# A change to a kernel

A Trainium2 kernel in raw Bass. Each change is traced through the code before it is run; then its result is given, and at the end why.

## The inputs

From the reference program:

~~~python
kernel_name = 'mk_gnn_preln_d1_gnn_r8_6d69e6'
~~~

The reference program's inputs, by name, type and shape:

~~~text
x: float32 [6250, 64]
src: int32 [200000]
dst: int32 [200000]
edge_attr_8: float32 [200000, 8]
L0_gnn_pp_W1: float32 [64, 64]
L0_gnn_pp_b1: float32 [64]
L0_gnn_pp_W2: float32 [64, 64]
L0_gnn_pp_b2: float32 [64]
L0_gnn_pi_W1: float32 [128, 64]
L0_gnn_pi_b1: float32 [64]
L0_gnn_pi_W2: float32 [64, 64]
L0_gnn_pi_b2: float32 [64]
L0_gnn_pi_W3: float32 [64, 512]
L0_gnn_ii_W1: float32 [64, 64]
L0_gnn_ii_b1: float32 [64]
L0_gnn_ii_W2: float32 [64, 64]
L0_gnn_ii_b2: float32 [64]
~~~

## The kernel

This version passes the check below. Parts that the changes do not touch are left out, as marked.

~~~python
from contextlib import ExitStack
import numpy as np
import concourse.bass as bass
from concourse import mybir
def program(nc, x, src, dst, edge_attr, pp_W1, pp_b1, pp_W2, pp_b2, pi_W1, pi_b1, pi_W2, pi_b2, pi_W3,
            ii_W1, ii_b1, ii_W2, ii_b2, out, u_tab, v_tab, loc_tab):
    f32, i32, u32, bf16 = mybir.dt.float32, mybir.dt.int32, mybir.dt.uint32, mybir.dt.bfloat16
    ALU, ACT, AX = mybir.AluOpType, mybir.ActivationFunctionType, mybir.AxisListType
    N, D = x.shape
    E, NB = edge_attr.shape
    P = 128
    EPS = 1e-5
    NPP = 50
    NP = N // NPP
    PAIRS = NPP // 2
    CHUNKS = [(q, min(4, PAIRS - q)) for q in range(0, PAIRS, 4)]
    HALVES = [(q, min(2, PAIRS - q)) for q in range(0, PAIRS, 2)]
    C_STARTS = 6
    HPC = 2
    TILES = 4
    GE = P * TILES
    UN = 4
    NG = -(-E // (GE * UN)) * UN
    ITERS = NG // UN
    FULL = E // GE
    PART = (E - FULL * GE) // TILES
    RB = 4
    RQ = NG // RB
    W = 64
    BW = 512
    NBLK = -(-N // BW)
    F = NB * D
    FC = F // P
    NBT = TILES * NB
    QT = P // TILES
    AHEAD = 2
    NR = 4
    EARLY = 6
    PIECE = -(-FULL // (len(HALVES) + EARLY))
    PIECES = [(lo, min(lo + PIECE, FULL)) for lo in range(0, FULL, PIECE)]
    assert NP * NPP == N and RQ * RB == NG and RQ <= P and PART * TILES + FULL * GE == E and F == FC * P
    assert 3 * NB <= QT and 2 * D == P and 2 * W == P
    ctx = ExitStack()
    with ctx:
        def sb(name, shape, dt=f32):
            return ctx.enter_context(nc.sbuf_tensor(name, shape, dt))
        def sem(name):
            return ctx.enter_context(nc.semaphore(name))
        def sems(name, n):
            return [sem(f"{name}{i}") for i in range(n)]
        x_sb = sb("x_sb", [NP, NPP * D])
        basis = sb("basis", [P, (NG + AHEAD) * NBT])
        src_e = sb("src_e", [P, (NG + UN) * TILES], i32)
        dst_e = sb("dst_e", [P, NG * TILES])
# ... lines 55 to 67 left out
        s_bias = sb("s_bias", [P, 1])
        fast = sb("fast", [1, 1], i32)
        idx_u = sb("idx_u", [P, UN, TILES], i32)
        idx_v = sb("idx_v", [P, TILES], i32)
        u_rows = sb("u_rows", [P, UN, TILES, D])
        v_rows = sb("v_rows", [P, TILES, 3, D], bf16)
        v_win = sb("v_win", [P, UN, 2, D], bf16)
        loc_bc = sb("loc_bc", [P, UN, GE], bf16)
        hot_t = sb("hot_t", [P, 2, GE], bf16)
        hot = sb("hot", [P, UN, TILES, W])
        s_sb = sb("s_sb", [P, TILES, D])
        st_sb = sb("st_sb", [P, 4, GE])
        b_parts = sb("b_parts", [P, UN, TILES, QT], bf16)
        b_rest = sb("b_rest", [P, 2, 2 * NBT])
        bt_sb = sb("bt_sb", [P, 2, P], bf16)
        o_sb = sb("o_sb", [P, 2, FC, GE])
        tt_sb = sb("tt_sb", [P, 2, 2 * P])
        t_sb = sb("t_sb", [P, 2, TILES, D + 1])
# ... lines 86 to 106 left out
        v_rest = tt_sb[0:NP, :, :].rearrange("p r (i d) -> p r i d", d=D)
        rowst = sb("rowst", [RQ, 4, RB])
        span1 = sb("span1", [1, 1])
        base_f = sb("base_f", [1, NG])
        ones1 = sb("ones1", [1, P])
        loc_rows = sb("loc_rows", [RQ, RB, TILES, P], bf16)
        src_rows = sb("src_rows", [RQ, RB, GE])
        dst_rows = sb("dst_rows", [RQ, RB, GE])
        src_raw = src_rows[:, :, :].bitcast(i32)
        dst_raw = dst_rows[:, :, :].bitcast(i32)
        dst_cut = st_sb[0:RQ, :, :]
        node_area = o_sb[0:NP, :, :, :].rearrange("p a c e -> p (a c e)")
        xn = node_area[:, 0:NPP * D].rearrange("p (i d) -> p i d", d=D)
# ... lines 120 to 123 left out
        spread_ps = ctx.enter_context(nc.psum_tensor("spread_ps", [P, TILES, FC * P], f32))
        bank = [spread_ps[:, i, :] for i in range(TILES)] + [
            ctx.enter_context(nc.psum_tensor(f"bank{i}", [P, 512], f32))[:, :] for i in range(TILES, 8)]
        vt_ps = bank[4]
        ut_ps, bt_ps = bank[5][:, 0:2 * P], bank[5][:, 2 * P:3 * P]
        z_ps, t_ps = bank[6][:, 0:2 * P], bank[6][:, 2 * P:2 * P + TILES * D]
        seg_ps = bank[7][0:D + 1, 0:W]
        x_in = sem("x_in")
        weights_in = sem("weights_in")
        padded = sem("padded")
        zeroed = sem("zeroed")
        consts = sem("consts")
        rows_in = sem("rows_in")
        rows_f = sem("rows_f")
        basis_in = sem("basis_in")
        ln = sem("ln")
        sq_done = sem("sq_done")
        normed_v = sem("normed_v")
        prep = sem("prep")
        wprep_pe = sem("wprep_pe")
        wprep_act = sem("wprep_act")
        spread_made = sem("spread_made")
        loc_made = sem("loc_made")
        ht_ps_ready = sem("ht_ps_ready")
        ht_ready = sem("ht_ready")
        a_ps_ready = sem("a_ps_ready")
        a_ready = sem("a_ready")
        uv_ps_ready = sem("uv_ps_ready")
# ... lines 152 to 160 left out
        starts_read = sem("starts_read")
        flag_ready = sem("flag_ready")
        held = sem("held")
        idx_ready = sems("idx_ready", UN)
# ... lines 165 to 204 left out
        stored = sem("stored")
        block = ctx.enter_context(nc.Block())
        def slot(u, lag):
            return (u - lag) % UN
        def count(it, u, lag):
            return it + 2 + (u - lag) // UN
        def dma_count(it, u, lag):
            return it + 1 + (u - lag) // UN
        def has(u, lag, first, last):
            return (not first or u >= lag) and (not last or u < lag)
        N_TAB = [16 * len(HALVES[i::NR]) * 2 for i in range(NR)]
        N_WEIGHT_DMAS = 17
        @block.sync
        def _(sp):
            xv = x.rearrange("(p i) d -> p (i d)", i=NPP)
            sp.dma_start(x_sb[:, :], xv).then_inc(x_in, 16)
            sp.wait_ge(padded, 1)
            for raw, idx in ((dst_raw, dst), (src_raw, src)):
                whole = (RB - 1) * RQ
                sp.dma_start(raw[:, 0:RB - 1, :], idx[0:whole * GE].rearrange(
                    "(b q e) -> q b e", b=RB - 1, e=GE)).then_inc(rows_in, 16)
                sp.dma_start(raw[0:FULL - whole, RB - 1, :], idx[whole * GE:FULL * GE].rearrange(
                    "(q e) -> q e", e=GE)).then_inc(rows_in, 16)
                sp.dma_start(raw[FULL - whole:FULL - whole + 1, RB - 1, 0:E - FULL * GE],
                             idx[FULL * GE:E].rearrange("(q e) -> q e", q=1)).then_inc(rows_in, 16)
            bv = basis[:, :].rearrange("p (g f) -> p g f", f=NBT)
            def load_basis(k):
                lo, hi = PIECES[k]
                sp.dma_start(bv[:, lo:hi, :], edge_attr[lo * GE:hi * GE, :].rearrange(
                    "(g p j) b -> p g (j b)", p=P, j=TILES)).then_inc(basis_in, 16)
            sp.wait_ge(weights_in, 16 * N_WEIGHT_DMAS)
            for k in range(EARLY):
                load_basis(k)
            u_v = u_tab.rearrange("(p i) d -> p i d", i=NPP)
            v_v = v_tab.rearrange("(p i) w d -> p i (w d)", i=NPP)
            for h, (q0, n) in enumerate(HALVES):
                sp.wait_ge(uv_ready, h + 1)
                sp.dma_start(u_v[:, 2 * q0:2 * (q0 + n), :], u_out[:, h % NR, 0:2 * n, :]).then_inc(
                    tables_out[h % NR], 16)
                sp.wait_ge(v_split, h + 1)
                sp.dma_start(v_v[:, 2 * q0:2 * (q0 + n), :],
                             v_parts[:, h % NR, 0:2 * n, :, :].rearrange("p i w d -> p i (w d)")
                             ).then_inc(tables_out[h % NR], 16)
                if EARLY + h < len(PIECES):
                    load_basis(EARLY + h)
                if h == len(HALVES) // 2:
                    sp.wait_ge(loc_made, 1)
                    sp.dma_start(loc_tab.rearrange("(b q) e -> q b e", b=RB),
                                 loc_rows[:, :, :, :].rearrange("q b j p -> q b (j p)")).then_inc(loc_out, 16)
            sp.dma_start(bv[0:PART, FULL, :], edge_attr[FULL * GE:E, :].rearrange(
                "(p j) b -> p (j b)", j=TILES)).then_inc(basis_in, 16)
            for i in range(NR):
                sp.wait_ge(tables_out[i], N_TAB[i])
            sp.wait_ge(loc_out, 16)
            sp.wait_ge(starts_read, 3)
            sp.wait_ge(flag_ready, 1)
            is_fast = sp.value_load(fast[0:1, 0:1], min_val=0, max_val=1)
            def body(it, first, last):
                for u in range(UN):
                    if has(u, 0, first, last):
                        start = sp.value_load(base_row[0:1, bass.ds(it * UN + u, 1)], min_val=0, max_val=N - W)
                        if not first:
                            sp.wait_ge(hot_t_ready[u], count(it, u, UN))
                        sp.dma_start(loc_bc[:, u, :], loc_tab[bass.ds(it * UN + u, 1), :].to_broadcast(
                            [P, GE])).then_inc(loc_in[u], 16)
                        if not first:
                            sp.wait_ge(vt_ready[u], count(it, u, UN))
                        sp.dma_start(v_win[0:W, u, :, :], v_tab[bass.ds(start, W), 0:2, :]).then_inc(v_in[u], 16)
                        sp.dma_start(v_win[W:P, u, 0, :], v_tab[bass.ds(start, W), 2, :]).then_inc(v_in[u], 16)
            with sp.If(is_fast):
                body(0, True, False)
                with sp.Fori(1, ITERS) as it:
                    body(it, False, False)
            ov = out.rearrange("(p i) d -> p (i d)", i=NPP)
            half = 24 * D
            sp.wait_ge(y_ready, 3)
            sp.dma_start(ov[:, 0:half], x_sb[:, 0:half]).then_inc(stored, 16)
            sp.wait_ge(y_ready, 7)
            sp.dma_start(ov[:, half:], x_sb[:, half:]).then_inc(stored, 16)
            sp.wait_ge(stored, 32)
        @block.gpsimd
        def _(pool):
            nc.gpsimd.memset(w1[:], 0.0)
            nc.gpsimd.memset(src_raw[:, RB - 1, :], 0)
            nc.gpsimd.memset(dst_raw[:, RB - 1, :], N)
            nc.gpsimd.memset(basis[:, FULL * NBT:], 0.0)
            pool.drain().then_inc(padded, 1)
            nc.gpsimd.memset(ident[:], 0.0).then_inc(zeroed, 1)
            pool.wait_ge(zeroed, 1)
            nc.gpsimd.affine_select(out=ident[:], in_=ident[:], compare_op=ALU.not_equal, fill=1.0, base=0,
                                    pattern=[[-1, P]], channel_multiplier=1).then_inc(consts, 1)
            nc.gpsimd.memset(ones1[:], 1.0)
            nc.gpsimd.memset(uvw[:], 0.0)
            nc.gpsimd.iota(iota_i[:, 0:1], pattern=[[0, 1]], base=0, channel_multiplier=1)
            pool.drain().then_inc(consts, 1)
            nc.gpsimd.iota(iota_f[:], pattern=[[1, BW]], base=0, channel_multiplier=0,
                           allow_small_or_imprecise_dtypes=True)
            nc.gpsimd.memset(v_win[:], 0.0)
            nc.gpsimd.memset(b_parts[:], 0.0)
            nc.gpsimd.memset(t_sb[:], 1.0)
            nc.gpsimd.memset(src_e[:, NG * TILES:], 0)
            nc.gpsimd.memset(acc[:], 0.0)
            pool.drain().then_inc(consts, 1)
            pool.wait_ge(rows_in, 96)
            nc.gpsimd.tensor_copy(dst_rows[:, :, :], dst_raw).then_inc(rows_f, 1)
            nc.gpsimd.tensor_copy(src_rows[:, :, :], src_raw).then_inc(rows_f, 1)
            pool.wait_ge(prep, 2)
            for b in range(RB):
                nc.gpsimd.tensor_scalar(loc_rows[:, b, :, :], dst_rows[:, b, :].rearrange("q (p j) -> q j p", j=TILES),
                                        rowst[:, 2, b:b + 1], None, ALU.subtract)
            pool.drain().then_inc(loc_made, 1)
            for i in range(NR):
                pool.wait_ge(tables_out[i], N_TAB[i])
            pool.wait_ge(flag_ready, 1)
            is_fast = pool.value_load(fast[0:1, 0:1], min_val=0, max_val=1)
            def body(it, first, last):
                for u in range(UN):
                    if has(u, 0, first, last):
                        pool.wait_ge(idx_ready[u], dma_count(it, u, 0))
                        if not first:
                            pool.wait_ge(ut_ps_ready[u], count(it, u, UN))
                        pool.sem_inc(held, 1)
                        for j in range(TILES):
                            pool.indirect_dma_start(
                                out=u_rows[:, u, j, :], out_offset=None, in_=u_tab[:, :],
                                in_offset=bass.IndirectOffsetOnAxis(ap=idx_u[:, u, j:j + 1].bitcast(u32), axis=0),
                            ).then_inc(u_in[u], 16)
            with pool.If(is_fast):
                body(0, True, False)
                with pool.Fori(1, ITERS) as it:
                    body(it, False, False)
            with pool.Else():
                v_lines = v_tab.rearrange("n w d -> n (w d)")
                with pool.Fori(0, NG) as g:
                    pool.wait_ge(g_idx, g + 1)
                    pool.sem_inc(held, 1)
                    for j in range(TILES):
                        pool.indirect_dma_start(
                            out=u_rows[:, 0, j, :], out_offset=None, in_=u_tab[:, :],
                            in_offset=bass.IndirectOffsetOnAxis(ap=idx_u[:, 0, j:j + 1].bitcast(u32), axis=0),
                        ).then_inc(g_rows, 16)
                        pool.indirect_dma_start(
                            out=v_rows[:, j, :, :].rearrange("p w d -> p (w d)"), out_offset=None, in_=v_lines,
                            in_offset=bass.IndirectOffsetOnAxis(ap=idx_v[:, j:j + 1].bitcast(u32), axis=0),
                        ).then_inc(g_rows, 16)
        @block.scalar
        def _(act):
# ... lines 352 to 376 left out
            def u_v_rows(h):
                n = HALVES[h][1]
                uv = bank[3 + h % 2][0:NP, 0:n * 4 * D].rearrange("p (i w d) -> p i w d", w=2, d=D)
                act.wait_ge(uv_ps_ready, h + 1)
                if h >= NR:
                    act.wait_ge(tables_out[h % NR], 32 * (h // NR))
                nc.scalar.copy(v_parts[:, h % NR, 0:2 * n, 0, :], uv[:, :, 1, :]).then_inc(v_first, 1)
                nc.scalar.copy(u_out[:, h % NR, 0:2 * n, :], uv[:, :, 0, :]).then_inc(uv_ready, 1)
            def v_second(h):
                n = HALVES[h][1]
                act.wait_ge(v_rested, h + 1)
                nc.scalar.copy(v_parts[:, h % NR, 0:2 * n, 2, :], v_rest[:, h % 2, 0:2 * n, :]).then_inc(v_first, 1)
            for c in range(len(CHUNKS) + 2):
                if c < len(CHUNKS):
                    n = CHUNKS[c][1] * NP
                    act.wait_ge(ht_ps_ready, c + 1)
                    if c >= 2:
                        act.wait_ge(a_ps_ready, c - 1)
                    nc.scalar.activation(h_t[:, c % 2, 0:n], bank[c % 2][:, 0:n], ACT.Relu).then_inc(ht_ready, 1)
                if 1 <= c <= len(CHUNKS):
                    k = c - 1
                    n = CHUNKS[k][1] * NP
# ... lines 399 to 402 left out
                    nc.scalar.activation(a_t[:, k % 2, 0:n], bank[(2, 5)[k % 2]][:, 0:n], ACT.Tanh,
                                         bias=b1col[:, 0:1]).then_inc(a_ready, 1)
                if c >= 2:
                    for h in range(HPC * (c - 2), min(HPC * (c - 1), len(HALVES))):
                        u_v_rows(h)
                        if h >= 1:
                            v_second(h - 1)
                    for k in range(2 * (c - 2), min(2 * (c - 1), 2 * TILES)):
                        act.wait_ge(cols_ps, k + 1)
                        dest = (src_gj if k < TILES else dst_gj)[:, :, k % TILES]
                        nc.scalar.copy(dest, bank[6 + k % 2][:, 0:NG]).then_inc(cols_read, 1)
            v_second(len(HALVES) - 1)
            act.wait_ge(consts, 3)
            act.wait_ge(flag_ready, 1)
            is_fast = act.value_load(fast[0:1, 0:1], min_val=0, max_val=1)
            def tanh_z(r):
                return nc.scalar.activation(tt_sb[:, r, :], z_ps, ACT.Tanh, bias=z_bias[:, 0:1])
            def copy_t(r):
                return nc.scalar.copy(t_sb[:, r, :, 0:D].rearrange("p (h q) c -> p q h c", h=2),
                                      t_ps.rearrange("p (q h c) -> p q h c", q=2, h=2))
            def copy_st(dest):
                tiles = dest.rearrange("p (q j e) -> p j q e", q=2, j=2)
                for j in range(2):
                    part = slice(j * D, (j + 1) * D)
                    for h in range(2):
                        last = nc.scalar.activation(tiles[h * D:(h + 1) * D, j], ut_ps[part].rearrange(
                            "p (q e) -> p q e", q=2), ACT.Identity, bias=s_bias[part, 0:1])
                return last
            def body(it, first, last):
                for u in range(UN):
                    if has(u, 0, first, last):
                        act.wait_ge(bt_ps_ready[u], count(it, u, 0))
                        if has(u, 2, first, False):
                            act.wait_ge(spread_ready[slot(u, 2)], count(it, u, 2))
                        nc.scalar.copy(bt_sb[:, u % 2, :], bt_ps).then_inc(bt_ready[u], 1)
                        nc.scalar.copy(idx_u[:, u, :], src_e[:, bass.ds(((it + 1) * UN + u) * TILES, TILES)]
                                       ).then_inc(idx_ready[u], 1)
                        if has(u, 2, first, False):
                            act.wait_ge(s2_ready[slot(u, 2)], count(it, u, 2))
                        copy_st(ut_sb[:, u % 2, :]).then_inc(ut_ready[u], 1)
                    if has(u, 2, first, last):
                        k = slot(u, 2)
                        act.wait_ge(z_ready[k], count(it, u, 2))
                        if has(u, 4, first, False):
                            act.wait_ge(t_ps_ready[slot(u, 4)], count(it, u, 4))
                        tanh_z(k % 2).then_inc(tt_ready[k], 1)
                        act.wait_ge(t_ps_ready[k], count(it, u, 2))
                        if has(u, 4, first, False):
                            act.wait_ge(seg_ready[slot(u, 4)], count(it, u, 4))
                        copy_t(k % 2).then_inc(t_ready[k], 1)
            with act.If(is_fast):
                for k in range(UN):
                    for s in (tt_ready, ut_ready, t_ready, bt_ready):
                        act.sem_inc(s[k], 1)
                body(0, True, False)
                with act.Fori(1, ITERS) as it:
                    body(it, False, False)
                body(ITERS, False, True)
            with act.Else():
                with act.Fori(0, NG) as g:
                    act.wait_ge(g_ps, g + 1)
                    copy_st(s2_sb[:, 0, :])
# ... lines 465 to 471 left out
        def _(dve):
# ... lines 473 to 478 left out
            nc.vector.tensor_tensor(stats[:, 0, :], bn[:, :, 1], bn[:, :, 4], ALU.add)
            nc.vector.tensor_tensor(stats[:, 1, :], bn[:, :, 1], bn[:, :, 4], ALU.subtract)
            nc.vector.tensor_tensor(stats[:, 2, :], bn[:, :, 2], bn[:, :, 5], ALU.add).then_inc(ln, 1)
            dve.wait_ge(ln, 2)
            nc.vector.scalar_tensor_tensor(out=stats[:, 5, :], in0=stats[:, 1, :], scalar=0.25,
                                           in1=stats[:, 1, :], op0=ALU.mult, op1=ALU.mult)
            nc.vector.tensor_scalar(stats[:, 2, :], stats[:, 2, :], 1.0 / D, EPS, ALU.mult, ALU.add)
            nc.vector.tensor_scalar(stats[:, 0, :], stats[:, 0, :], 0.5, None, ALU.mult).then_inc(ln, 1)
            dve.wait_ge(ln, 3)
            nc.vector.tensor_tensor(stats[:, 3, :], stats[:, 2, :], stats[:, 5, :], ALU.add).then_inc(ln, 2)
            dve.wait_ge(consts, 2)
            nc.vector.tensor_copy(ident_b[:], ident[:])
            nc.vector.tensor_scalar(iota_i[:, 1:2], iota_i[:, 0:1], W - 1, None, ALU.bitwise_and)
            nc.vector.tensor_scalar(iota_i[:, 0:1], iota_i[:, 0:1], NB - 1, None, ALU.bitwise_and).then_inc(ln, 1)
            dve.wait_ge(ln, 6)
            nc.vector.tensor_copy(iota_p[:], iota_i[:, 1:2])
# ... lines 495 to 498 left out
            for c, (q0, n) in enumerate(CHUNKS):
                for i in range(2 * q0, 2 * (q0 + n)):
                    last = nc.vector.tensor_scalar(xn[:, i, :], x3[:, i, :], stats[:, 0, i:i + 1],
                                                   stats[:, 5, i:i + 1], ALU.subtract, ALU.mult)
                last.then_inc(normed_v, 1)
            dve.wait_ge(ln, 7)
            dve.wait_ge(consts, 3)
            nc.vector.tensor_scalar(spread[:], iota_f[:, 0:NB].unsqueeze(2).to_broadcast([P, NB, D]),
                                    iota_8[:, 0:1], None, ALU.is_equal).then_inc(spread_made, 1)
            def split_v(halves):
                for h in halves:
                    n = HALVES[h][1]
                    uv = bank[3 + h % 2][0:NP, 0:n * 4 * D].rearrange("p (i w d) -> p i w d", w=2, d=D)
                    r, parts = v_rest[:, h % 2, 0:2 * n, :], v_parts[:, h % NR, 0:2 * n]
                    dve.wait_ge(v_first, 2 * h + 1)
                    dve.wait_ge(uv_ready, h + 1)
                    if h >= 2:
                        dve.wait_ge(v_split, h - 1)
                    nc.vector.tensor_tensor(r, uv[:, :, 1, :], parts[:, :, 0, :], ALU.subtract).then_inc(v_rested, 1)
            def finish_v(halves):
                for h in halves:
                    n = HALVES[h][1]
                    r, parts = v_rest[:, h % 2, 0:2 * n, :], v_parts[:, h % NR, 0:2 * n]
                    dve.wait_ge(v_first, min(2 * h + 3, 2 * len(HALVES)))
                    nc.vector.tensor_tensor(parts[:, :, 1, :], r, parts[:, :, 2, :], ALU.subtract).then_inc(v_split, 1)
            dve.wait_ge(rows_f, 1)
            nc.vector.tensor_reduce(out=rowst[:, 0, :], in_=dst_rows[:], axis=AX.X, op=ALU.min).then_inc(prep, 1)
            dve.wait_ge(prep, 1)
            nc.vector.tensor_scalar(rowst[:, 2, :], rowst[:, 0, :], float(N - W), None, ALU.min).then_inc(prep, 1)
            nc.vector.scalar_tensor_tensor(out=dst_cut, in0=dst_rows[:], scalar=float(N), in1=dst_rows[:],
                                           op0=ALU.is_lt, op1=ALU.mult).then_inc(prep, 1)
            dve.wait_ge(prep, 3)
            nc.vector.tensor_reduce(out=rowst[:, 1, :], in_=dst_cut, axis=AX.X, op=ALU.max).then_inc(prep, 1)
            dve.wait_ge(prep, 4)
            nc.vector.tensor_tensor(rowst[:, 3, :], rowst[:, 1, :], rowst[:, 2, :], ALU.subtract).then_inc(prep, 1)
            def windows():
                dve.wait_ge(starts_ps, 1)
                nc.vector.tensor_reduce(out=span1[:, 0:1], in_=bank[6][0:1, 0:NG], axis=AX.X,
                                        op=ALU.max).then_inc(starts_read, 1)
                nc.vector.tensor_copy(base_f[:], bank[7][0:1, 0:NG]).then_inc(starts_read, 1)
                dve.wait_ge(starts_read, 1)
                nc.vector.tensor_scalar(fast[:], span1[:, 0:1], float(W), None, ALU.is_lt).then_inc(flag_ready, 1)
                nc.vector.tensor_copy(base_row[:], bank[7][0:1, 0:NG]).then_inc(starts_read, 1)
            for h in range(len(HALVES)):
                split_v([h])
                if h >= 1:
                    finish_v([h - 1])
                if h == HPC * (C_STARTS - 1) - 1:
                    windows()
            finish_v([len(HALVES) - 1])
            dve.wait_ge(cols_read, 2 * TILES)
            dve.wait_ge(starts_ps, 2)
            nc.vector.tensor_tensor(loc_e[:, :].rearrange("p (g j) -> p g j", j=TILES), dst_gj,
                                    bank[6][:, 0:NG].unsqueeze(2).to_broadcast([P, NG, TILES]),
                                    ALU.subtract).then_inc(starts_read, 1)
            dve.wait_ge(starts_read, 4)
            dve.wait_ge(consts, 3)
            dve.wait_ge(flag_ready, 1)
            is_fast = dve.value_load(fast[0:1, 0:1], min_val=0, max_val=1)
            def products(r):
                return nc.vector.tensor_tensor(
                    o_sb[:, r, :, :].rearrange("p c (j e) -> p j c e", j=TILES),
                    s2_sb[:, r, :].rearrange("p (j e) -> p j e", j=TILES).unsqueeze(2).to_broadcast(
                        [P, TILES, FC, P]),
                    spread_ps[:, :, :].rearrange("p j (c e) -> p j c e", c=FC), ALU.mult)
            def split_views(s):
                return b_parts[:, s:s + 2, :, :], b_rest[:, s // 2, :].rearrange("p (s t b) -> p s t b", s=2, b=NB)
            def split_values(n):
                return basis[:, bass.ds(n * NBT, 2 * NBT)].rearrange("p (s t b) -> p s t b", s=2, b=NB)
            def split_first(n, s, used):
                parts, _ = split_views(s)
                if used is not None:
                    dve.wait_ge(bt_ps_ready[s + 1], used)
                nc.vector.tensor_copy(parts[:, :, :, 0:NB], split_values(n)).then_inc(part1[s], 1)
            def split_rest(n, s, made):
                parts, left = split_views(s)
                dve.wait_ge(part1[s], made)
                nc.vector.tensor_tensor(left, split_values(n), parts[:, :, :, 0:NB], ALU.subtract
                                        ).then_inc(rest[s], 1)
            def split_second(s, made):
                parts, left = split_views(s)
                dve.wait_ge(rest[s], made)
                nc.vector.tensor_copy(parts[:, :, :, NB:2 * NB], left).then_inc(part2[s], 1)
            def split_third(s, made):
                parts, left = split_views(s)
                dve.wait_ge(part2[s], made)
                nc.vector.tensor_tensor(parts[:, :, :, 2 * NB:3 * NB], left, parts[:, :, :, NB:2 * NB],
                                        ALU.subtract).then_inc(part3[s], 1)
            def body(it, first, last):
                for u in range(UN):
                    n = it * UN + u
                    if has(u, 4, first, last):
                        k = slot(u, 4)
                        start = dve.value_load(base_row[0:1, bass.ds(n - UN, 1)], min_val=0, max_val=N - W)
                        window = acc[:, bass.ds(start, W)]
                        if has(u, 5, first, False):
                            dve.wait_ge(acc_done[slot(u, 5)], count(it, u, 5))
                        dve.wait_ge(seg_ready[k], count(it, u, 4))
                        nc.vector.tensor_tensor(window, window, seg_ps, ALU.add).then_inc(acc_done[k], 1)
                    split = u % 2 == 1 and has(u, 0, first, last)
                    if split:
                        split_first(n + 1, (u + 1) % UN,
                                    None if first and u + 2 < UN else count(it, u + 2, UN))
                    if has(u, 1, first, last):
                        k = slot(u, 1)
                        dve.wait_ge(ut_ready[k], count(it, u, 1))
                        dve.wait_ge(vt_ready[k], count(it, u, 1))
                        if has(u, 3, first, False):
                            dve.wait_ge(o_ready[slot(u, 3)], count(it, u, 3))
                        nc.vector.tensor_tensor(s2_sb[:, k % 2, :], ut_sb[:, k % 2, :], vt_ps,
                                                ALU.add).then_inc(s2_ready[k], 1)
                    if split:
                        split_rest(n + 1, (u + 1) % UN, count(it, u + 1, 0))
                    if has(u, 0, first, last):
                        dve.wait_ge(loc_in[u], 16 * dma_count(it, u, 0))
                        if has(u, 2, first, False):
                            dve.wait_ge(vt_ready[slot(u, 2)], count(it, u, 2))
                        nc.vector.tensor_scalar(hot_t[:, u % 2, :], loc_bc[:, u, :], iota_p[:, 0:1], None,
                                                ALU.is_equal).then_inc(hot_t_ready[u], 1)
                    if split:
                        split_second((u + 1) % UN, count(it, u + 1, 0))
                    if has(u, 2, first, last):
                        k = slot(u, 2)
                        if has(u, 6, first, False):
                            dve.wait_ge(seg_ready[k], count(it, u, 6))
                        nc.vector.tensor_tensor(
                            hot[:, k, :, :],
                            loc_e[:, bass.ds((n - 2) * TILES, TILES)].unsqueeze(2).to_broadcast([P, TILES, W]),
                            iota_f[:, 0:W].unsqueeze(1).to_broadcast([P, TILES, W]),
                            ALU.is_equal).then_inc(hot_ready[k], 1)
                    if split:
                        split_third((u + 1) % UN, count(it, u + 1, 0))
                    if has(u, 1, first, last):
                        k = slot(u, 1)
                        dve.wait_ge(s2_ready[k], count(it, u, 1))
                        if has(u, 3, first, False):
                            dve.wait_ge(z_ready[slot(u, 3)], count(it, u, 3))
                        dve.wait_ge(spread_ready[k], count(it, u, 1))
                        products(k % 2).then_inc(o_ready[k], 1)
            with dve.If(is_fast):
                for k in range(UN):
                    for s in (hot_t_ready, hot_ready, s2_ready, part1, rest, part2, part3, o_ready, acc_done):
                        dve.sem_inc(s[k], 1)
                for k in range(UN):
                    nc.vector.tensor_copy(idx_u[:, k, :], src_e[:, k * TILES:(k + 1) * TILES]
                                          ).then_inc(idx_ready[k], 1)
                dve.wait_ge(basis_in, 16 * (len(PIECES) + 1))
                split_first(0, 0, None)
                split_rest(0, 0, 2)
                split_second(0, 2)
                split_third(0, 2)
                body(0, True, False)
                with dve.Fori(1, ITERS) as it:
                    body(it, False, False)
                body(ITERS, False, True)
                for k in range(UN):
                    dve.wait_ge(acc_done[k], ITERS + 1)
            with dve.Else():
                dve.wait_ge(basis_in, 16 * (len(PIECES) + 1))
                dve.sem_inc(g_seg, 1)
                with dve.Fori(0, NG) as g:
                    nc.vector.tensor_copy(idx_u[:, 0, :], src_e[:, bass.ds(g * TILES, TILES)])
                    nc.vector.tensor_copy(idx_v[:], dst_e[:, bass.ds(g * TILES, TILES)])
                    nc.vector.tensor_copy(dcur[:], dst_e[:, bass.ds(g * TILES, TILES)])
                    values = basis[:, bass.ds(g * NBT, NBT)].rearrange("p (t b) -> p t b", b=NB)
                    parts = b_parts[:, 0, :, :]
                    left = b_rest[:, 0, 0:NBT].rearrange("p (t b) -> p t b", b=NB)
                    nc.vector.tensor_copy(parts[:, :, 0:NB], values)
                    dve.drain()
                    nc.vector.tensor_scalar(idx_v[:], idx_v[:], float(N - 1), None, ALU.min).then_inc(g_idx, 1)
                    nc.vector.tensor_tensor(left, values, parts[:, :, 0:NB], ALU.subtract)
                    dve.drain()
                    nc.vector.tensor_copy(parts[:, :, NB:2 * NB], left)
                    dve.drain()
                    nc.vector.tensor_tensor(parts[:, :, 2 * NB:3 * NB], left, parts[:, :, NB:2 * NB],
                                            ALU.subtract).then_inc(g_parts, 1)
                    dve.wait_ge(g_rows, (g + 1) * (2 * TILES * 16))
                    nc.vector.tensor_tensor(s_sb[:], u_rows[:, 0], v_rows[:, :, 0, :], ALU.add)
# ... lines 677 to 683 left out
                    dve.sem_inc(held, 1)
                    with dve.Fori(0, NBLK) as blk:
                        dve.wait_ge(g_seg, g * NBLK + blk + 1)
                        for j in range(TILES):
                            last = nc.vector.tensor_scalar(hot_blk[:, j, :], iota_f[:], dcur[:, j:j + 1], None,
                                                           ALU.is_equal)
                        last.then_inc(g_hot, 1)
                        dve.drain()
                        nc.vector.tensor_scalar(dcur[:], dcur[:], -float(BW), None, ALU.add)
                        dve.wait_ge(g_seg, g * NBLK + blk + 2)
                        nc.vector.tensor_tensor(acc[:, bass.ds(blk * BW, BW)], acc[:, bass.ds(blk * BW, BW)],
# ... lines 695 to 697 left out
            for c in range(7):
                n = min(8, NPP - 8 * c) * D
                dve.wait_ge(y_ps, c + 1)
                nc.vector.tensor_tensor(x_sb[:, c * 512:c * 512 + n], x_sb[:, c * 512:c * 512 + n],
                                        bank[c][0:NP, 0:n], ALU.add).then_inc(y_ready, 1)
        @block.tensor
        def _(pe):
            TWICE = (slice(0, D), slice(D, P))
            pe.wait_ge(consts, 2)
            pe.wait_ge(weights_in, 16 * N_WEIGHT_DMAS)
            for k in range(3):
# ... lines 709 to 731 left out
            def columns(k):
                rows = src_rows if k < TILES else dst_rows
                pe.wait_ge(rows_f, 2)
                if k >= 2:
                    pe.wait_ge(cols_read, k - 1)
                for b in range(RB):
                    last = nc.tensor.transpose(
                        bank[6 + k % 2][:, b * RQ:(b + 1) * RQ],
                        rows[:, b, :].rearrange("q (p j) -> q j p", j=TILES)[:, k % TILES, :], ident[0:RQ, 0:RQ])
                last.then_inc(cols_ps, 1)
            def starts():
                pe.wait_ge(prep, 5)
                pe.wait_ge(cols_read, 2 * TILES)
                for b in range(RB):
                    for r, k in ((3, 6), (2, 7)):
                        last = nc.tensor.transpose(bank[k][0:1, b * RQ:(b + 1) * RQ], rowst[:, r, b:b + 1],
                                                   ident[0:RQ, 0:RQ])
                last.then_inc(starts_ps, 1)
            for c in range(len(CHUNKS) + 2):
                if c < len(CHUNKS):
                    q0, n = CHUNKS[c]
                    pe.wait_ge(normed_v, c + 1)
# ... lines 754 to 760 left out
                    last.then_inc(ht_ps_ready, 1)
                if 1 <= c <= len(CHUNKS):
                    k = c - 1
                    n = CHUNKS[k][1] * NP
# ... lines 765 to 769 left out
                if c >= 2:
                    k = c - 2
                    pe.wait_ge(a_ready, k + 1)
                    pe.wait_ge(wprep_act, 3)
                    for h in range(HPC * k, min(HPC * (k + 1), len(HALVES))):
                        q0, n = HALVES[h]
                        if h >= 2:
                            pe.wait_ge(uv_ready, h - 1)
# ... lines 778 to 783 left out
                        last.then_inc(uv_ps_ready, 1)
                    for k in range(2 * (c - 2), min(2 * (c - 1), 2 * TILES)):
                        columns(k)
                    if c == C_STARTS:
# ... lines 788 to 793 left out
            pe.wait_ge(spread_made, 1)
            pe.wait_ge(uv_ready, len(HALVES))
            pe.wait_ge(v_split, len(HALVES))
            pe.wait_ge(consts, 3)
            pe.wait_ge(flag_ready, 1)
            is_fast = pe.value_load(fast[0:1, 0:1], min_val=0, max_val=1)
            def transpose_rows(rows):
                for q in range(2):
                    last = nc.tensor.transpose(ut_ps[:, q * P:(q + 1) * P],
                                               rows[:, 2 * q:2 * q + 2, :].rearrange("p j k -> p (j k)"), ident[:])
                return last
            def transpose_parts(k):
                return nc.tensor.matmul(bt_ps, b_parts[:, k, :, :].rearrange("p t q -> p (t q)"), ident_b[:],
                                        start=True, stop=True)
            def spread_basis(r):
                for c in range(FC):
                    for j in range(TILES):
                        q = slice(QT * j, QT * j + 3 * NB)
                        last = nc.tensor.matmul(spread_ps[:, j, c * P:(c + 1) * P],
                                                spread[q, 2 * c:2 * c + 2, :].rearrange("p b k -> p (b k)"),
                                                bt_sb[q, r, :], start=True, stop=True)
                return last
            def z_group(r):
                for c in range(FC):
                    for h in range(2):
                        last = nc.tensor.matmul(z_ps[h * D:(h + 1) * D, 0:2 * P], g_sb[:, c, :],
                                                o_sb[:, r, c, 2 * h * P:(2 * h + 2) * P],
                                                start=(c == 0), stop=(c == FC - 1))
                return last
            def t_transposes(r):
                for q in range(2):
                    last = nc.tensor.transpose(t_ps[:, q * P:(q + 1) * P], tt_sb[:, r, q * P:(q + 1) * P], ident[:])
                return last
            def body(it, first, last_pass):
                for u in range(UN):
                    if has(u, 0, first, last_pass):
                        pe.wait_ge(u_in[u], 64 * dma_count(it, u, 0))
                        if has(u, 1, first, False):
                            pe.wait_ge(ut_ready[slot(u, 1)], count(it, u, 1))
                        transpose_rows(u_rows[:, u]).then_inc(ut_ps_ready[u], 1)
                        pe.wait_ge(part3[u - u % 2], count(it, u, 0))
                        transpose_parts(u).then_inc(bt_ps_ready[u], 1)
                    if has(u, 1, first, last_pass):
                        k = slot(u, 1)
                        pe.wait_ge(bt_ready[k], count(it, u, 1))
                        if has(u, 2, first, False):
                            pe.wait_ge(o_ready[slot(u, 2)], count(it, u, 2))
                        spread_basis(k % 2).then_inc(spread_ready[k], 1)
                    if has(u, 2, first, last_pass):
                        k = slot(u, 2)
                        pe.wait_ge(o_ready[k], count(it, u, 2))
                        if has(u, 3, first, False):
                            pe.wait_ge(t_ready[slot(u, 3)], count(it, u, 3))
                        z_group(k % 2).then_inc(z_ready[k], 1)
                    if has(u, 0, first, last_pass):
                        pe.wait_ge(v_in[u], 32 * dma_count(it, u, 0))
                        if has(u, 1, first, False):
                            pe.wait_ge(s2_ready[slot(u, 1)], count(it, u, 1))
                        pe.wait_ge(hot_t_ready[u], count(it, u, 0))
                        for w in range(2):
                            for half in TWICE:
                                last = nc.tensor.matmul(vt_ps[half, :], v_win[:, u, w, :], hot_t[:, u % 2, :],
                                                        start=(w == 0), stop=(w == 1))
                        last.then_inc(vt_ready[u], 1)
                    if has(u, 3, first, last_pass):
                        k = slot(u, 3)
                        pe.wait_ge(t_ready[k], count(it, u, 3))
                        pe.wait_ge(hot_ready[k], count(it, u, 3))
                        if has(u, 4, first, False):
                            pe.wait_ge(acc_done[slot(u, 4)], count(it, u, 4))
                        for j in range(TILES):
                            last = nc.tensor.matmul(seg_ps, t_sb[:, k % 2, j, :], hot[:, k, j, :],
                                                    start=(j == 0), stop=(j == TILES - 1))
                        last.then_inc(seg_ready[k], 1)
                    if has(u, 2, first, last_pass):
                        k = slot(u, 2)
                        pe.wait_ge(tt_ready[k], count(it, u, 2))
                        t_transposes(k % 2).then_inc(t_ps_ready[k], 1)
# ... lines 872 to 906 left out
NAMES = ["x", "src", "dst", "edge_attr_8"] + ["L0_gnn_" + n for n in (
    "pp_W1", "pp_b1", "pp_W2", "pp_b2", "pi_W1", "pi_b1", "pi_W2", "pi_b2", "pi_W3", "ii_W1", "ii_b1", "ii_W2",
    "ii_b2")]
def kernel(**inputs):
# ... lines 911 to 914 left out
    aps = [nc.dram_tensor(n, arrays[n].shape, mybir.dt.from_np(arrays[n].dtype), kind="ExternalInput").ap()
# ... lines 916 to 918 left out
    out = nc.dram_tensor("out", (n_nodes, d), f32, kind="ExternalOutput").ap()
    u_tab = nc.dram_tensor("u_tab", (n_nodes, d), f32).ap()
    v_tab = nc.dram_tensor("v_tab", (n_nodes, 3, d), mybir.dt.bfloat16).ap()
    loc_tab = nc.dram_tensor("loc_tab", (392, 512), mybir.dt.bfloat16).ap()
# ... lines 923 to 926 left out
~~~

## The check

Each version is built for the chip and then run in the instruction-level simulator with its race detector on. The run must end, and the outputs must be finite and agree with the reference within bounds. A version can fail by a data race, a semaphore race, a deadlock, NaN or inf, wrong values, a read of memory that it has not written, or a refusal by the build. The simulator fills memory that was never written with NaN and refuses most reads of bytes that still belong to an earlier tile.

## Change 1, to the kernel above

~~~diff
--- before.py
+++ after.py
@@ -35,10 +35,12 @@
     QT = P // TILES
     AHEAD = 2
     NR = 4
-    EARLY = 6
-    PIECE = -(-FULL // (len(HALVES) + EARLY))
+    EARLY, LATE, NEED = 6, 5, 4
+    HALF_PIECES = 6
+    PIECE = -(-FULL // (EARLY + HALF_PIECES + LATE))
     PIECES = [(lo, min(lo + PIECE, FULL)) for lo in range(0, FULL, PIECE)]
     assert NP * NPP == N and RQ * RB == NG and RQ <= P and PART * TILES + FULL * GE == E and F == FC * P
+    assert (EARLY + HALF_PIECES) * PIECE >= UN * NEED + AHEAD and len(PIECES) > EARLY + HALF_PIECES
     assert 3 * NB <= QT and 2 * D == P and 2 * W == P
     ctx = ExitStack()
     with ctx:
@@ -136,6 +138,7 @@
         rows_in = sem("rows_in")
         rows_f = sem("rows_f")
         basis_in = sem("basis_in")
+        late_basis_in = sem("late_basis_in")
         ln = sem("ln")
         sq_done = sem("sq_done")
         normed_v = sem("normed_v")
@@ -214,6 +217,7 @@
             return (not first or u >= lag) and (not last or u < lag)
         N_TAB = [16 * len(HALVES[i::NR]) * 2 for i in range(NR)]
         N_WEIGHT_DMAS = 17
+        N_LATE = len(PIECES) - EARLY - HALF_PIECES + 1
         @block.sync
         def _(sp):
             xv = x.rearrange("(p i) d -> p (i d)", i=NPP)
@@ -231,7 +235,8 @@
             def load_basis(k):
                 lo, hi = PIECES[k]
                 sp.dma_start(bv[:, lo:hi, :], edge_attr[lo * GE:hi * GE, :].rearrange(
-                    "(g p j) b -> p g (j b)", p=P, j=TILES)).then_inc(basis_in, 16)
+                    "(g p j) b -> p g (j b)", p=P, j=TILES)).then_inc(
+                        basis_in if k < EARLY + HALF_PIECES else late_basis_in, 16)
             sp.wait_ge(weights_in, 16 * N_WEIGHT_DMAS)
             for k in range(EARLY):
                 load_basis(k)
@@ -245,20 +250,23 @@
                 sp.dma_start(v_v[:, 2 * q0:2 * (q0 + n), :],
                              v_parts[:, h % NR, 0:2 * n, :, :].rearrange("p i w d -> p i (w d)")
                              ).then_inc(tables_out[h % NR], 16)
-                if EARLY + h < len(PIECES):
+                if h < HALF_PIECES:
                     load_basis(EARLY + h)
                 if h == len(HALVES) // 2:
                     sp.wait_ge(loc_made, 1)
                     sp.dma_start(loc_tab.rearrange("(b q) e -> q b e", b=RB),
                                  loc_rows[:, :, :, :].rearrange("q b j p -> q b (j p)")).then_inc(loc_out, 16)
-            sp.dma_start(bv[0:PART, FULL, :], edge_attr[FULL * GE:E, :].rearrange(
-                "(p j) b -> p (j b)", j=TILES)).then_inc(basis_in, 16)
+            sp.wait_ge(flag_ready, 1)
+            is_fast = sp.value_load(fast[0:1, 0:1], min_val=0, max_val=1)
+            sp.wait_ge(starts_read, 3)
+            def load_basis_rest():
+                for k in range(EARLY + HALF_PIECES, len(PIECES)):
+                    load_basis(k)
+                sp.dma_start(bv[0:PART, FULL, :], edge_attr[FULL * GE:E, :].rearrange(
+                    "(p j) b -> p (j b)", j=TILES)).then_inc(late_basis_in, 16)
             for i in range(NR):
                 sp.wait_ge(tables_out[i], N_TAB[i])
             sp.wait_ge(loc_out, 16)
-            sp.wait_ge(starts_read, 3)
-            sp.wait_ge(flag_ready, 1)
-            is_fast = sp.value_load(fast[0:1, 0:1], min_val=0, max_val=1)
             def body(it, first, last):
                 for u in range(UN):
                     if has(u, 0, first, last):
@@ -273,8 +281,11 @@
                         sp.dma_start(v_win[W:P, u, 0, :], v_tab[bass.ds(start, W), 2, :]).then_inc(v_in[u], 16)
             with sp.If(is_fast):
                 body(0, True, False)
+                load_basis_rest()
                 with sp.Fori(1, ITERS) as it:
                     body(it, False, False)
+            with sp.Else():
+                load_basis_rest()
             ov = out.rearrange("(p i) d -> p (i d)", i=NPP)
             half = 24 * D
             sp.wait_ge(y_ready, 3)
@@ -313,10 +324,10 @@
                 nc.gpsimd.tensor_scalar(loc_rows[:, b, :, :], dst_rows[:, b, :].rearrange("q (p j) -> q j p", j=TILES),
                                         rowst[:, 2, b:b + 1], None, ALU.subtract)
             pool.drain().then_inc(loc_made, 1)
+            pool.wait_ge(flag_ready, 1)
+            is_fast = pool.value_load(fast[0:1, 0:1], min_val=0, max_val=1)
             for i in range(NR):
                 pool.wait_ge(tables_out[i], N_TAB[i])
-            pool.wait_ge(flag_ready, 1)
-            is_fast = pool.value_load(fast[0:1, 0:1], min_val=0, max_val=1)
             def body(it, first, last):
                 for u in range(UN):
                     if has(u, 0, first, last):
@@ -412,7 +423,6 @@
                         dest = (src_gj if k < TILES else dst_gj)[:, :, k % TILES]
                         nc.scalar.copy(dest, bank[6 + k % 2][:, 0:NG]).then_inc(cols_read, 1)
             v_second(len(HALVES) - 1)
-            act.wait_ge(consts, 3)
             act.wait_ge(flag_ready, 1)
             is_fast = act.value_load(fast[0:1, 0:1], min_val=0, max_val=1)
             def tanh_z(r):
@@ -521,16 +531,24 @@
                     r, parts = v_rest[:, h % 2, 0:2 * n, :], v_parts[:, h % NR, 0:2 * n]
                     dve.wait_ge(v_first, min(2 * h + 3, 2 * len(HALVES)))
                     nc.vector.tensor_tensor(parts[:, :, 1, :], r, parts[:, :, 2, :], ALU.subtract).then_inc(v_split, 1)
-            dve.wait_ge(rows_f, 1)
-            nc.vector.tensor_reduce(out=rowst[:, 0, :], in_=dst_rows[:], axis=AX.X, op=ALU.min).then_inc(prep, 1)
-            dve.wait_ge(prep, 1)
-            nc.vector.tensor_scalar(rowst[:, 2, :], rowst[:, 0, :], float(N - W), None, ALU.min).then_inc(prep, 1)
-            nc.vector.scalar_tensor_tensor(out=dst_cut, in0=dst_rows[:], scalar=float(N), in1=dst_rows[:],
-                                           op0=ALU.is_lt, op1=ALU.mult).then_inc(prep, 1)
-            dve.wait_ge(prep, 3)
-            nc.vector.tensor_reduce(out=rowst[:, 1, :], in_=dst_cut, axis=AX.X, op=ALU.max).then_inc(prep, 1)
-            dve.wait_ge(prep, 4)
-            nc.vector.tensor_tensor(rowst[:, 3, :], rowst[:, 1, :], rowst[:, 2, :], ALU.subtract).then_inc(prep, 1)
+            def rows_step(step):
+                if step == 0:
+                    dve.wait_ge(rows_f, 1)
+                    nc.vector.tensor_reduce(out=rowst[:, 0, :], in_=dst_rows[:], axis=AX.X,
+                                            op=ALU.min).then_inc(prep, 1)
+                elif step == 1:
+                    dve.wait_ge(prep, 1)
+                    nc.vector.tensor_scalar(rowst[:, 2, :], rowst[:, 0, :], float(N - W), None,
+                                            ALU.min).then_inc(prep, 1)
+                    nc.vector.scalar_tensor_tensor(out=dst_cut, in0=dst_rows[:], scalar=float(N), in1=dst_rows[:],
+                                                   op0=ALU.is_lt, op1=ALU.mult).then_inc(prep, 1)
+                elif step == 2:
+                    dve.wait_ge(prep, 3)
+                    nc.vector.tensor_reduce(out=rowst[:, 1, :], in_=dst_cut, axis=AX.X,
+                                            op=ALU.max).then_inc(prep, 1)
+                    dve.wait_ge(prep, 4)
+                    nc.vector.tensor_tensor(rowst[:, 3, :], rowst[:, 1, :], rowst[:, 2, :],
+                                            ALU.subtract).then_inc(prep, 1)
             def windows():
                 dve.wait_ge(starts_ps, 1)
                 nc.vector.tensor_reduce(out=span1[:, 0:1], in_=bank[6][0:1, 0:NG], axis=AX.X,
@@ -539,12 +557,17 @@
                 dve.wait_ge(starts_read, 1)
                 nc.vector.tensor_scalar(fast[:], span1[:, 0:1], float(W), None, ALU.is_lt).then_inc(flag_ready, 1)
                 nc.vector.tensor_copy(base_row[:], bank[7][0:1, 0:NG]).then_inc(starts_read, 1)
+            rows_step(0)
             for h in range(len(HALVES)):
                 split_v([h])
                 if h >= 1:
                     finish_v([h - 1])
+                if h % 2 == 1:
+                    rows_step((h + 1) // 2)
                 if h == HPC * (C_STARTS - 1) - 1:
                     windows()
+                    dve.wait_ge(flag_ready, 1)
+                    is_fast = dve.value_load(fast[0:1, 0:1], min_val=0, max_val=1)
             finish_v([len(HALVES) - 1])
             dve.wait_ge(cols_read, 2 * TILES)
             dve.wait_ge(starts_ps, 2)
@@ -552,9 +575,6 @@
                                     bank[6][:, 0:NG].unsqueeze(2).to_broadcast([P, NG, TILES]),
                                     ALU.subtract).then_inc(starts_read, 1)
             dve.wait_ge(starts_read, 4)
-            dve.wait_ge(consts, 3)
-            dve.wait_ge(flag_ready, 1)
-            is_fast = dve.value_load(fast[0:1, 0:1], min_val=0, max_val=1)
             def products(r):
                 return nc.vector.tensor_tensor(
                     o_sb[:, r, :, :].rearrange("p c (j e) -> p j c e", j=TILES),
@@ -642,19 +662,23 @@
                 for k in range(UN):
                     nc.vector.tensor_copy(idx_u[:, k, :], src_e[:, k * TILES:(k + 1) * TILES]
                                           ).then_inc(idx_ready[k], 1)
-                dve.wait_ge(basis_in, 16 * (len(PIECES) + 1))
+                dve.wait_ge(basis_in, 16 * (EARLY + HALF_PIECES))
                 split_first(0, 0, None)
                 split_rest(0, 0, 2)
                 split_second(0, 2)
                 split_third(0, 2)
                 body(0, True, False)
-                with dve.Fori(1, ITERS) as it:
+                with dve.Fori(1, NEED) as it:
+                    body(it, False, False)
+                dve.wait_ge(late_basis_in, 16 * N_LATE)
+                with dve.Fori(NEED, ITERS) as it:
                     body(it, False, False)
                 body(ITERS, False, True)
                 for k in range(UN):
                     dve.wait_ge(acc_done[k], ITERS + 1)
             with dve.Else():
-                dve.wait_ge(basis_in, 16 * (len(PIECES) + 1))
+                dve.wait_ge(basis_in, 16 * (EARLY + HALF_PIECES))
+                dve.wait_ge(late_basis_in, 16 * N_LATE)
                 dve.sem_inc(g_seg, 1)
                 with dve.Fori(0, NG) as g:
                     nc.vector.tensor_copy(idx_u[:, 0, :], src_e[:, bass.ds(g * TILES, TILES)])
~~~

### Trace

1. The diff, in order.
 - Constants: `EARLY, LATE, NEED = 6, 5, 4`, `HALF_PIECES = 6`, a new `PIECE`, a new assert.
 - New semaphore `late_basis_in`; new `N_LATE`.
 - `load_basis` picks its semaphore by `k`.
 - SP half loop: `h < HALF_PIECES`. The tail DMA moves into `load_basis_rest()`. The `flag_ready` wait, `is_fast` load and `starts_read` wait move above the table waits.
 - SP If: `load_basis_rest()` after `body(0)`, and a new Else.
 - Pool: flag wait and load move above the table waits.
 - ACT: `act.wait_ge(consts, 3)` removed.
 - DVE: row statistics become `rows_step(0..2)`, spread over the half loop (`rowst`, `dst_cut`, `prep`).
 - DVE: `is_fast` is loaded after `windows()`; the later `consts` and `flag_ready` waits are removed.
 - DVE fast path: wait on `basis_in`, loop split at `NEED`, wait on `late_basis_in`. Slow path: both waits.

2. Numbers. `loc_tab` has 392 rows and is viewed as "(b q) e" with RB = 4, so NG = 392, RQ = 98, ITERS = 98. D = 64, GE = 512, and the input name `edge_attr_8` gives NB = 8, so NBT = 32. E lies in 198657..200704. The third row DMA needs a nonempty remainder, so FULL is 388..391. `PIECE = ceil(FULL / 17)` = 23 for each of these, and there are 17 pieces (16 * 23 = 368, then the rest). PAIRS = 25 gives 13 halves and 7 chunks. The assert reads 12 * 23 = 276 >= 18 and 17 > 12, so it holds. N_LATE = 17 - 12 + 1 = 6.

3. Do the semaphore counts match the DMAs? Pieces 0..5 load early and 6..11 load in halves 0..5, all on `basis_in`: 12 * 16 = 192. The wait is `16 * (EARLY + HALF_PIECES)` = 192, the whole total. Pieces 12..16 plus the tail use `late_basis_in`: 6 * 16 = 96, waited for as `16 * N_LATE` = 96. The Trainium skill's DMA page warns that with several DMAs in flight on one semaphore a partial count proves nothing about a given one. Both waits ask for the full total, so neither can be met by a mixture.

4. Can DVE read a basis group that has not landed? `split_first(0, 0, None)` reads groups 0 and 1. In the body, odd `u` reads n+1 and n+2: it=0, u=1 reads 2,3; it=0, u=3 reads 4,5. The last trip of `Fori(1, NEED)` is it=3, where u=3 gives n=15 and groups 16,17. Groups 0..275 are covered by `basis_in`. The next trip, it=4, u=1, reads 18,19, after `dve.wait_ge(late_basis_in, ...)`. The last trip, it=97, u=3, has n=391 and reads 392,393, which only the pool memset of `basis[:, FULL * NBT:]` writes; SP waited `padded`, and the late DMA wait carries that order to DVE. The tail's `bv[0:PART, FULL, :]` overlaps that memset, and SP's `padded` wait orders it too. Late DMAs write from group 276 up while DVE reads at most group 17, so those accesses are disjoint.

5. Does splitting the loop disturb a count? `count(it, u, lag)` uses `it` alone: 1, 2, 3 from the first Fori and 4..97 from the second. Every `it` runs once, with `first` and `last` both False. PE, ACT, Pool and SP keep one loop over 1..97, so increments stay paired.

6. Can SP hang? The moved `flag_ready` wait comes after all 13 halves. The flag is raised by DVE at h = 2 * 5 - 1 = 9, inside `windows()`, which waits on `starts_ps`. PE reaches `starts()` around c = 6 (the call is in left-out lines), needing `prep` 5 and `cols_read` 8. ACT gives the eight column reads at c = 2..5. ACT at h = 8 waits `tables_out[0]` 64, that is SP's half 4, whose `v_split` 5 comes from `finish_v([4])` at DVE h = 5. None of these needs SP past half 12. SP's half 6 waits on `loc_made`, examined next.

7. Does the spreading of `rows_step` close a cycle? Step 0 runs before the halves; step 1 runs at h = 1 and step 2 at h = 3; h = 5, 7, 9, 11 pass steps 3..6, which match no branch. Reaching the end of h = 1 needs `v_first` 3, which ACT gives at c = 2 from `u_v_rows(0)`, `u_v_rows(1)` and `v_second(0)`; the last waits on `v_rested` 1 from split_v(0). No `prep` is needed there. Step 1 brings `prep` to 2 then 3, Pool writes `loc_rows`, and `loc_made` rises. Step 2 at h = 3 brings 4 then 5. DVE waits for PE's starts only at h = 9. The chain runs forward.

8. Is the later `dst_cut` a new overlap? It is `st_sb[0:RQ]`. `ut_sb` and `s2_sb` are defined in left-out lines; by their uses they may be views of it. ACT's first `copy_st` into `ut_sb` follows its `flag_ready` wait. The flag follows `starts_ps`, which follows `prep` 5, the increment after the last `dst_cut` read. In the halves, ACT writes `v_parts` and `u_out` and DVE writes `v_rest`, which is in `tt_sb`. Whether `v_parts` or `u_out` lies in `st_sb` is not printed; in the old code ACT's first such writes had no wait on `prep`, so an overlap would already have been unordered there. The `rowst` columns read by Pool (2) and written by step 2 (1 and 3) differ.

9. Does ACT lose its order after Pool's third `consts` group? ACT later writes `t_sb` over the 1.0 memset and reads the `src_e` tail. DVE still has `dve.wait_ge(consts, 3)` before `spread`, ahead of `windows()`. So drain, then DVE, then `flag_ready`, then ACT is an ordered chain. DVE's own removed wait is covered by that same line, and its `flag_ready` wait is moved beside the load.

10. Is `is_fast` read after its write? On DVE the load follows `dve.wait_ge(flag_ready, 1)`, and `fast` is written once. On Pool and SP each load follows its own flag wait. SP's `base_row` loads come after `starts_read` 3, the increment of the `base_row` copy; DVE still waits for 4.

11. Both SP arms load the rest. In the fast arm `body(0, True, False)` has no ready waits, so the late DMAs are issued before any wait on the loop engines, and DVE's stop at it = 4 is certain to be released. Slow-path DVE waits for both totals. The If/Else pairing has the form used on the other engines. The second DVE Fori adds four `value_load` instructions; the page text for registers gives no limit that this reaches, and the Trainium skill does not say more.

12. Weighing. The riskiest new access is DVE's basis read while the last six loads are still in flight. It is closed by 276 loaded groups against 18 needed, and by the exact 96 wait before it = 4. The ACT wait removal is closed by DVE's retained `consts` wait before the flag. Left-out lines and register pressure carry the remaining doubt. The forecast is that the version will pass.

Verdict before the run: it passes the check (chance of passing: 88 in 100).

### Result

The version passed the check.

## Why change 1 passed

A near version failed with a semaphore race:

~~~text
SemaphoreRace: SP (I-225) increments semaphore 107:basis_in from 192 to 208 and is not ordered after DVE (I-1237)'s wait for it >= 192, which can be met by SP (I-61) (incremented it to 16), SP (I-62) (incremented it to 32), SP (I-63) (incremented it to 48), SP (I-64) (incremented it to 64), SP (I-65) (incremented it to 80), SP (I-66) (incremented it to 96), SP (I-71) (incremented it to 112), SP (I-76) (incremented it to 128), SP (I-81) (incremented it to 144), SP (I-86) (incremented it to 160), SP (I-91) (incremented it to 176), SP (I-96) (incremented it to 192) and also by SP (I-62) (incremented it to 32), SP (I-63) (incremented it to 48), SP (I-64) (incremented it to 64), SP (I-65) (increm [cut]
~~~

From that version to this one:

~~~diff
--- before.py
+++ after.py
@@ -139,4 +139,5 @@
         rows_f = sem("rows_f")
         basis_in = sem("basis_in")
+        late_basis_in = sem("late_basis_in")
         ln = sem("ln")
         sq_done = sem("sq_done")
@@ -217,4 +218,5 @@
         N_TAB = [16 * len(HALVES[i::NR]) * 2 for i in range(NR)]
         N_WEIGHT_DMAS = 17
+        N_LATE = len(PIECES) - EARLY - HALF_PIECES + 1
         @block.sync
         def _(sp):
@@ -234,5 +236,6 @@
                 lo, hi = PIECES[k]
                 sp.dma_start(bv[:, lo:hi, :], edge_attr[lo * GE:hi * GE, :].rearrange(
-                    "(g p j) b -> p g (j b)", p=P, j=TILES)).then_inc(basis_in, 16)
+                    "(g p j) b -> p g (j b)", p=P, j=TILES)).then_inc(
+                        basis_in if k < EARLY + HALF_PIECES else late_basis_in, 16)
             sp.wait_ge(weights_in, 16 * N_WEIGHT_DMAS)
             for k in range(EARLY):
@@ -261,5 +264,5 @@
                     load_basis(k)
                 sp.dma_start(bv[0:PART, FULL, :], edge_attr[FULL * GE:E, :].rearrange(
-                    "(p j) b -> p (j b)", j=TILES)).then_inc(basis_in, 16)
+                    "(p j) b -> p (j b)", j=TILES)).then_inc(late_basis_in, 16)
             for i in range(NR):
                 sp.wait_ge(tables_out[i], N_TAB[i])
@@ -668,5 +671,5 @@
                 with dve.Fori(1, NEED) as it:
                     body(it, False, False)
-                dve.wait_ge(basis_in, 16 * (len(PIECES) + 1))
+                dve.wait_ge(late_basis_in, 16 * N_LATE)
                 with dve.Fori(NEED, ITERS) as it:
                     body(it, False, False)
@@ -675,5 +678,6 @@
                     dve.wait_ge(acc_done[k], ITERS + 1)
             with dve.Else():
-                dve.wait_ge(basis_in, 16 * (len(PIECES) + 1))
+                dve.wait_ge(basis_in, 16 * (EARLY + HALF_PIECES))
+                dve.wait_ge(late_basis_in, 16 * N_LATE)
                 dve.sem_inc(g_seg, 1)
                 with dve.Fori(0, NG) as g:
~~~

The risk is DVE starting its loop while six basis loads are still in flight. Early groups are safe only if the wait proves that the twelve early loads have landed.

The near version put every load on `basis_in`. Its early wait was for 192, but the message says SP (I-225) raises `basis_in` "from 192 to 208 and is not ordered after DVE (I-1237)'s wait for it >= 192". SP does not wait for the early loads before it issues the late ones either, so a late load could help meet the early wait. The DMA skill page gives the same reason: a DMA adds to its semaphore engine by engine, so a second DMA in flight can fill a count before the first has landed. On a chip such an early pass could let `split_first` read basis groups not yet landed (not run).

This version selects `basis_in if k < EARLY + HALF_PIECES else late_basis_in`, and the tail also increments `late_basis_in`. Each wait now asks for its semaphore's whole total: 12 loads, 192; 5 pieces plus the tail, 96. `dve.wait_ge(late_basis_in, 16 * N_LATE)` stands before `dve.Fori(NEED, ITERS)`. Before it, DVE reads no group above 17, while the early loads cover 0 to 275. The kernel before the change was safe on one semaphore because it waited for the full `16 * (len(PIECES) + 1)`.

The trace in hindsight. The forecast was right. Step 3 decided it: 192 and 96 are full totals, and it names the danger of several DMAs on one semaphore, which is the near version's fault. Step 4 supports it: the last trip before the late wait reads groups 16 and 17, the next trip 18 and 19, and the early loads reach 275. The recounts of 17 pieces, the flag at h = 9 and `v_first` 3 also hold.

Steps 6 and 8 rested on left-out lines: the call of `starts()` and the aliases of `st_sb`. The pass settles the doubt about registers, and in the simulator, on the paths that ran, those about `dst_cut` and the removed `consts` waits; it settles nothing about their order on the chip.

To carry over. When a change makes a consumer wait for only the first part of a series of DMAs, check that the later DMAs, if ordered neither after that wait nor after the increments it counts, increment a different semaphore, and that each wait asks for its own semaphore's full total, apart from increments so ordered.
